# A change to a kernel

A Trainium2 kernel in Tile for eight cores. Each change is traced through the code before it is run; then its result is given, and at the end why.

## The inputs

From the reference program:

~~~python
kernel_name = 'mk_flamingo_gated_d1_seqx_r2_1afa08'
~~~

The reference program's inputs, by name, type and shape, before any split over the cores:

~~~text
x: bfloat16 [4, 2048, 512]
ctx_1024: bfloat16 [4, 77, 512]
g_xattn: bfloat16 [1]
g_ffn: bfloat16 [1]
L0_xattn_ln_gamma: bfloat16 [512]
L0_xattn_ln_beta: bfloat16 [512]
L0_xattn_w_q: bfloat16 [512, 1024]
L0_xattn_w_kv: bfloat16 [512, 2048]
L0_xattn_w_out: bfloat16 [1024, 512]
L0_xattn_b_out: bfloat16 [512]
L0_xattn_gate: bfloat16 [1]
L0_ffn_gate_w: bfloat16 [10, 512]
L0_ffn_gate_b: bfloat16 [10]
L0_ffn_expert_w: bfloat16 [8, 512, 512]
L0_ffn_expert_b: bfloat16 [8, 512]
~~~

## The kernel

This version passes the check below. Lines that stand in the diff are not repeated here, as marked.

~~~python
from concourse import mybir, bass
from concourse.libnrt import PhysicalAddress, get_dma_mask_from_physical, logical_to_physical_core_id
from concourse.masks import make_identity
BF = mybir.dt.bfloat16
F32 = mybir.dt.float32
ET = mybir.EngineType
ALU = mybir.AluOpType
ACTF = mybir.ActivationFunctionType
AX = mybir.AxisListType
NT = 8
D = 512
H = 16
SK = 77
E = 8
NE = 10
# ... lines 16 to 21 stand in the diff
        "ctx_1024": (("core_a", "core_b"), None, None),
    }
def _route(arm):
    dst = logical_to_physical_core_id(arm.logical - arm.logical % 8)
    pa = PhysicalAddress.from_phys(dst)
    return dict(pid=pa.pnc, routing_id=pa.rid,
                dma_engine_mask=get_dma_mask_from_physical(arm.pa.phys, dst))
def _arrivals(arm):
    base = arm.logical - arm.logical % 8
    return sum(get_dma_mask_from_physical(logical_to_physical_core_id(base + r), arm.pa.phys).bit_count()
               for r in range(1, 8))
def kernel(tc, ins, outs):
    nc = tc.nc
    xf = ins["x"][:, :, :].flatten_outer_dims()
    ctx = ins["ctx_1024"][:, :, :].flatten_outer_dims()
    wq, wkv, wout = ins["L0_xattn_w_q"], ins["L0_xattn_w_kv"], ins["L0_xattn_w_out"]
# ... lines 38 to 43 stand in the diff
        tc.tile_pool(name="dram", bufs=1, space=bass.MemoryType.DRAM) as dp,
        tc.psum_pool(name="ps_s", bufs=3) as ps_s,
        tc.psum_pool(name="ps_mm", bufs=3) as ps_mm,
        tc.psum_pool(name="ps_tr", bufs=2) as ps_tr,
    ):
        ctx_sb = cp.tile([SK, D], BF, name="ctx_sb")
        nc.sync.dma_start(out=ctx_sb[:], in_=ctx)
        x_sb = [cp.tile([128, D], BF, name=f"x{t}") for t in range(NT)]
        wkv_v = wkv[:, :].rearrange("(a p) n -> p a n", p=128)
# ... lines 53 to 61 stand in the diff
        nc.sync.dma_start(out=lnp[4:8, :], in_=ins["L0_xattn_ln_beta"][:].rearrange("(a p) -> a p", p=128))
        wq_v = wq[:, :].rearrange("(a p) n -> p a n", p=128)
        for a in range(4):
            nc.sync.dma_start(out=wk_sb[a][:], in_=wkv_v[:, a, 0:1024])
        for t in range(1, 4):
            nc.sync.dma_start(out=x_sb[t][:], in_=xf[t * 128:(t + 1) * 128, :])
        for a in range(4):
            nc.sync.dma_start(out=wq_sb[a][:], in_=wq_v[:, a, :])
        gsc = cp.tile([128, 3], BF, name="gsc")
        for i, nm in enumerate(("g_xattn", "L0_xattn_gate", "g_ffn")):
            nc.sync.dma_start(out=gsc[:, i:i + 1], in_=ins[nm][:].unsqueeze(0).to_broadcast([128, 1]))
        bo_sb = cp.tile([1, D], BF, name="bo_sb")
        nc.sync.dma_start(out=bo_sb[:], in_=ins["L0_xattn_b_out"][:].unsqueeze(0))
        gw_sb = cp.tile([NE, D], BF, name="gw_sb")
        nc.sync.dma_start(out=gw_sb[:], in_=gw[:, :])
        gbr = cp.tile([1, NE], BF, name="gbr")
# ... lines 78 to 83 stand in the diff
        for a in range(0, 8, 4):
            nc.sync.dma_start(out=wo_sb[:, a:a + 4, :], in_=wo_v[:, a:a + 4, :])
# ... lines 86 to 92 stand in the diff
        nc.gpsimd.memset(mhalf[:], -0.5)
        ones1 = cp.tile([1, 128], BF, name="ones1")
        nc.gpsimd.memset(ones1[:], 1.0)
        e80 = cp.tile([1, 128], BF, name="e80")
        nc.gpsimd.memset(e80[:], 0.0)
        nc.gpsimd.memset(e80[:, PACK - 9 * 128:PACK - 9 * 128 + 1], 1.0)
        kbd = cp.tile([128, 8, 2 * SK], BF, name="kbd")
        nc.gpsimd.memset(kbd[:], 0.0)
# ... lines 101 to 112 stand in the diff
        nc.tensor.transpose(lnT_ps[:, 0, 0:8], lnp[:, :], ident[0:8, 0:8])
        gamT = cp.tile([128, 4], F32, name="gamT")
        nc.vector.tensor_copy(gamT[:], lnT_ps[:, 0, 0:4])
        betT = cp.tile([128, 4], BF, name="betT")
        nc.vector.tensor_copy(betT[:], lnT_ps[:, 0, 4:8])
        cT_ps = tr_tile()
        for a in range(4):
# ... lines 120 to 139 stand in the diff
            mv = wp.tile([128, 2], F32, name="mv", bufs=4)
            nc.vector.bn_aggr(mv[:], st[:])
# ... lines 142 to 152 stand in the diff
                for a in range(4):
                    nc.tensor.matmul(bq_ps[:, p:p + 1], lhsT=wq_sb[a][:, p * 128:(p + 1) * 128], rhs=betT[:, a:a + 1],
# ... lines 155 to 327 stand in the diff
~~~

## The check

Each version is built for the chip and then run in the instruction-level simulator with its race detector on. The run must end, and the outputs must be finite and agree with the reference within bounds. A version can fail by a data race, a semaphore race, a deadlock, NaN or inf, wrong values, a read of memory that it has not written, or a refusal by the build. The simulator fills memory that was never written with NaN and refuses most reads of bytes that still belong to an earlier tile. Tile gives a tile its slot at its first write; tiles of one tag take their slots in the order in which the code first writes them, while other ready work may be reordered; a deadlock over slots is found when the kernel is built.

## Change 1, to the kernel above

~~~diff
--- before.py
+++ after.py
@@ -16,6 +16,13 @@
 PACK = H * SK
 NB = 10
 EPS = 1e-5
+NS = 6
+CAP = NS * 128
+NSLOT = (2 * CAP - E) // 128 + E
+DUMP = E * CAP
+GDUMP = NSLOT * 128
+I32 = mybir.dt.int32
+U32 = mybir.dt.uint32
 def input_shard_spec():
     return {
         "x": (("core_a", "core_b"), "hbm", None),
@@ -38,6 +45,7 @@
     ew, eb = ins["L0_ffn_expert_w"], ins["L0_ffn_expert_b"]
     gw, gb = ins["L0_ffn_gate_w"], ins["L0_ffn_gate_b"]
     outf = outs[0][:, :, :].flatten_outer_dims()
+    Sync = mybir.DependencyInfo(mybir.DependencyClass.Sync, mybir.DependencyReason.DATA)
     with (
         tc.sbuf_pool(name="const", bufs=1) as cp,
         tc.sbuf_pool(name="work", bufs=2) as wp,
@@ -53,9 +61,8 @@
         wk_sb = [cp.tile([128, 1024], BF, name=f"wk{a}") for a in range(4)]
         wv_sb = [cp.tile([128, 1024], BF, name=f"wv{a}") for a in range(4)]
         wq_sb = [cp.tile([128, 1024], BF, name=f"wq{a}") for a in range(4)]
-        wqg = wq_sb
         wo_sb = cp.tile([128, 8, D], BF, name="wo_sb")
-        ew_sb = [cp.tile([128, 4, D], BF, name=f"ew{e}") for e in range(E)]
+        ew_sb = cp.tile([128, E, 4, D], BF, name="ew_sb")
         lnp = cp.tile([8, 128], BF, name="lnp")
         nc.sync.dma_start(out=x_sb[0][:], in_=xf[0:128, :])
         nc.sync.dma_start(out=lnp[0:4, :], in_=ins["L0_xattn_ln_gamma"][:].rearrange("(a p) -> a p", p=128))
@@ -78,6 +85,8 @@
         nc.sync.dma_start(out=gbr[:], in_=gb[:].unsqueeze(0))
         eb_sb = cp.tile([E, D], BF, name="eb_sb")
         nc.sync.dma_start(out=eb_sb[:], in_=eb[:, :])
+        ebr = cp.tile([1, E, D], BF, name="ebr")
+        nc.sync.dma_start(out=ebr[:], in_=eb[:, :].unsqueeze(0))
         for a in range(4):
             nc.sync.dma_start(out=wv_sb[a][:], in_=wkv_v[:, a, 1024:2048])
         wo_v = wout[:, :].rearrange("(a p) n -> p a n", p=128)
@@ -86,7 +95,7 @@
         for t in range(4, NT):
             nc.sync.dma_start(out=x_sb[t][:], in_=xf[t * 128:(t + 1) * 128, :])
         for e in range(E):
-            nc.sync.dma_start(out=ew_sb[e][:], in_=ew[e, :, :].rearrange("(a p) n -> p a n", p=128))
+            nc.sync.dma_start(out=ew_sb[:, e, :, :], in_=ew[e, :, :].rearrange("(a p) n -> p a n", p=128))
         ident = cp.tile([128, 128], BF, name="ident")
         make_identity(nc, ident[:])
         mhalf = cp.tile([128, 1], F32, name="mhalf")
@@ -101,12 +110,44 @@
         VW_PAD = 128 + 2 * SK + 128
         vbd = cp.tile([128, 8, VW_PAD], BF, name="vbd")
         nc.gpsimd.memset(vbd[:], 0.0)
+        P_bufs = [cp.tile([128, NB * 128], BF, name=f"P{i}") for i in range(2)]
+        for i in range(2):
+            nc.gpsimd.memset(P_bufs[i][:, PACK:], 0.0)
+            nc.gpsimd.memset(P_bufs[i][:, PACK:PACK + 1], 1.0)
+        onesb = cp.tile([128, 128], BF, name="onesb")
+        nc.gpsimd.memset(onesb[:], 1.0)
+        tri = cp.tile([128, 128], BF, name="tri")
+        nc.gpsimd.affine_select(out=tri[:], in_=onesb[:], pattern=[[1, 128]], compare_op=ALU.is_gt,
+                                fill=0.0, base=0, channel_multiplier=-1)
+        iota10 = cp.tile([128, NE], F32, name="iota10")
+        nc.gpsimd.iota(iota10[:], [[1, NE]], base=0, channel_multiplier=0, allow_small_or_imprecise_dtypes=True)
+        ebase = cp.tile([128, E], F32, name="ebase")
+        nc.gpsimd.iota(ebase[:], [[CAP, E]], base=0, channel_multiplier=0, allow_small_or_imprecise_dtypes=True)
+        k128 = cp.tile([1, NS], F32, name="k128")
+        nc.gpsimd.iota(k128[:], [[128, NS]], base=0, channel_multiplier=0, allow_small_or_imprecise_dtypes=True)
+        siota = cp.tile([1, NSLOT], F32, name="siota")
+        nc.gpsimd.iota(siota[:], [[1, NSLOT]], base=0, channel_multiplier=0, allow_small_or_imprecise_dtypes=True)
+        ones8 = cp.tile([1, E], F32, name="ones8")
+        nc.gpsimd.memset(ones8[:], 1.0)
+        ones1f = cp.tile([1, 128], F32, name="ones1f")
+        nc.gpsimd.memset(ones1f[:], 1.0)
+        zrow = cp.tile([128, D], BF, name="zrow")
+        nc.gpsimd.memset(zrow[:], 0.0)
+        pos = [cp.tile([128, NE], F32, name=f"pos{t}") for t in range(NS)]
+        for t in range(NS):
+            nc.gpsimd.memset(pos[t][:, E:], 1.0e6)
+        eew = [cp.tile([128, 2], F32, name=f"eew{t}") for t in range(NT)]
+        for t in range(NT):
+            nc.gpsimd.memset(eew[t][:], 1.0)
         th = cp.tile([128, 3], F32, name="th")
         nc.scalar.activation(th[:], gsc[:], ACTF.Tanh)
         t1 = cp.tile([128, 1], F32, name="t1")
         nc.vector.tensor_tensor(t1[:], th[:, 0:1], th[:, 1:2], ALU.mult)
-        def tr_tile():
-            return ps_tr.tile([128, 8, 128], BF, name="tr")
+        xs_d = dp.tile([DUMP + 128, D], BF, name="xs_d")
+        ys_d = dp.tile([GDUMP + 128, D], BF, name="ys_d")
+        nc.sync.dma_start(out=ys_d[GDUMP:, :], in_=zrow[:])
+        def tr_tile(shape=(128, 8, 128), dt=BF):
+            return ps_tr.tile(list(shape), dt, name="tr")
         def mm_tile():
             return ps_mm.tile([128, D], F32, name="mm")
         lnT_ps = tr_tile()
@@ -120,20 +161,24 @@
             nc.tensor.transpose(cT_ps[:, a, 0:SK], ctx_sb[:, a * 128:(a + 1) * 128], ident[0:SK, 0:SK])
         ctxT = cp.tile([128, 4, SK], BF, name="ctxT")
         nc.vector.tensor_copy(ctxT[:], cT_ps[:, 0:4, 0:SK])
-        for p in range(8):
-            kp = mm_tile()
-            for a in range(4):
-                nc.tensor.matmul(kp[:, 0:SK], lhsT=wk_sb[a][:, p * 128:(p + 1) * 128], rhs=ctxT[:, a, :],
-                                 start=(a == 0), stop=(a == 3))
-            nc.scalar.mul(kbd[0:64, p, 0:SK], kp[0:64, 0:SK], 0.125)
-            nc.vector.tensor_scalar(kbd[64:128, p, SK:2 * SK], kp[64:128, 0:SK], 0.125, None, ALU.mult)
         xT = [cp.tile([128, 4, 512], BF, name=f"xT{h}") for h in range(2)]
+        qT = [cp.tile([128, 8, 512], BF, name=f"qT{h}") for h in range(2)]
+        bq = cp.tile([128, 8], F32, name="bq")
+        vw = [cp.tile([128, D], BF, name=f"vw{b}") for b in range(NB)]
+        gwT = cp.tile([128, 4, NE], BF, name="gwT")
         def rstd_of(var_ap, eps2, scl):
             v2 = wp.tile([128, 1], F32, name="v2", bufs=4)
             nc.gpsimd.tensor_scalar(v2[:], var_ap, scl, eps2, ALU.mult, ALU.add)
             r = wp.tile([128, 1], F32, name="rstd", bufs=4)
             nc.gpsimd.tensor_tensor(r[:], v2[:], mhalf[:], ALU.pow)
             return r
+        def prep_k(p):
+            kp = mm_tile()
+            for a in range(4):
+                nc.tensor.matmul(kp[:, 0:SK], lhsT=wk_sb[a][:, p * 128:(p + 1) * 128], rhs=ctxT[:, a, :],
+                                 start=(a == 0), stop=(a == 3))
+            nc.scalar.mul(kbd[0:64, p, 0:SK], kp[0:64, 0:SK], 0.125)
+            nc.vector.tensor_scalar(kbd[64:128, p, SK:2 * SK], kp[64:128, 0:SK], 0.125, None, ALU.mult)
         def ln1(t):
             st = wp.tile([128, 6], F32, name="st", bufs=4)
             nc.vector.bn_stats(st[:], x_sb[t][:])
@@ -142,11 +187,12 @@
             r = rstd_of(mv[:, 1:2], EPS * EPS, 1.0 + EPS)
             xn = wp.tile([128, D], BF, name="xn", bufs=3)
             nc.vector.tensor_scalar(xn[:], x_sb[t][:], mv[:, 0:1], r[:], ALU.subtract, ALU.mult)
+            return xn
+        def ln1_t(t, xn):
             tp = tr_tile()
             for a in range(4):
                 nc.tensor.transpose(tp[:, a, :], xn[:, a * 128:(a + 1) * 128], ident[:])
             nc.scalar.copy(xT[t // 4][:, :, (t % 4) * 128:(t % 4 + 1) * 128], tp[:, 0:4, :])
-        bq = cp.tile([128, 8], F32, name="bq")
         def prep_wq():
             bq_ps = mm_tile()
             for p in range(8):
@@ -155,173 +201,387 @@
                                      start=(a == 0), stop=(a == 3))
             nc.vector.tensor_copy(bq[:], bq_ps[:, 0:8])
             for a in range(4):
-                nc.vector.tensor_scalar(wqg[a][:], wq_sb[a][:], gamT[:, a:a + 1], None, ALU.mult)
-        qT = [cp.tile([128, 8, 512], BF, name=f"qT{h}") for h in range(2)]
-        def qproj(h):
-            for p in range(8):
-                qp = mm_tile()
-                for a in range(4):
-                    nc.tensor.matmul(qp[:], lhsT=wqg[a][:, p * 128:(p + 1) * 128], rhs=xT[h][:, a, :],
-                                     start=(a == 0), stop=(a == 3))
-                nc.scalar.activation(qT[h][:, p, :], qp[:], ACTF.Identity, bias=bq[:, p:p + 1])
-        vw = [cp.tile([128, D], BF, name=f"vw{b}") for b in range(NB)]
-        def prep_v():
-            for p in range(8):
-                vp = mm_tile()
-                for a in range(4):
-                    nc.tensor.matmul(vp[:, 0:SK], lhsT=wv_sb[a][:, p * 128:(p + 1) * 128], rhs=ctxT[:, a, :],
-                                     start=(a == 0), stop=(a == 3))
-                nc.scalar.copy(vbd[0:64, p, 128:128 + SK], vp[0:64, 0:SK])
-                nc.vector.tensor_copy(vbd[64:128, p, 128 + SK:128 + 2 * SK], vp[64:128, 0:SK])
-            for b in range(NB):
-                lo, hi = b * 128, min((b + 1) * 128, PACK)
-                pairs = [p for p in range(8) if p * 2 * SK < hi and (p + 1) * 2 * SK > lo]
-                vwp = mm_tile()
-                for i, p in enumerate(pairs):
-                    off = 128 + lo - p * 2 * SK
-                    w = min(128, VW_PAD - off)
-                    last = i == len(pairs) - 1 and b != NB - 1
-                    nc.tensor.matmul(vwp[:], lhsT=vbd[:, p, off:off + 128], rhs=wo_sb[:, p, :],
-                                     start=(i == 0), stop=last)
-                if b == NB - 1:
-                    nc.tensor.matmul(vwp[:], lhsT=e80[:], rhs=bo_sb[:], start=False, stop=True)
-                if b % 2:
-                    nc.scalar.activation(vw[b][:], vwp[:], ACTF.Copy, scale=t1[:])
-                else:
-                    nc.vector.tensor_scalar(vw[b][:], vwp[:], t1[:], None, ALU.mult)
-        gwT = cp.tile([128, 4, NE], BF, name="gwT")
+                nc.vector.tensor_scalar(wq_sb[a][:], wq_sb[a][:], gamT[:, a:a + 1], None, ALU.mult)
+        def qproj(h, p):
+            qp = mm_tile()
+            for a in range(4):
+                nc.tensor.matmul(qp[:], lhsT=wq_sb[a][:, p * 128:(p + 1) * 128], rhs=xT[h][:, a, :],
+                                 start=(a == 0), stop=(a == 3))
+            nc.scalar.activation(qT[h][:, p, :], qp[:], ACTF.Identity, bias=bq[:, p:p + 1])
+        def prep_v(p):
+            vp = mm_tile()
+            for a in range(4):
+                nc.tensor.matmul(vp[:, 0:SK], lhsT=wv_sb[a][:, p * 128:(p + 1) * 128], rhs=ctxT[:, a, :],
+                                 start=(a == 0), stop=(a == 3))
+            nc.scalar.copy(vbd[0:64, p, 128:128 + SK], vp[0:64, 0:SK])
+            nc.vector.tensor_copy(vbd[64:128, p, 128 + SK:128 + 2 * SK], vp[64:128, 0:SK])
+        def prep_vw(b):
+            lo, hi = b * 128, min((b + 1) * 128, PACK)
+            pairs = [p for p in range(8) if p * 2 * SK < hi and (p + 1) * 2 * SK > lo]
+            vwp = mm_tile()
+            for i, p in enumerate(pairs):
+                off = 128 + lo - p * 2 * SK
+                last = i == len(pairs) - 1 and b != NB - 1
+                nc.tensor.matmul(vwp[:], lhsT=vbd[:, p, off:off + 128], rhs=wo_sb[:, p, :],
+                                 start=(i == 0), stop=last)
+            if b == NB - 1:
+                nc.tensor.matmul(vwp[:], lhsT=e80[:], rhs=bo_sb[:], start=False, stop=True)
+            if b % 2:
+                nc.scalar.activation(vw[b][:], vwp[:], ACTF.Copy, scale=t1[:])
+            else:
+                nc.vector.tensor_scalar(vw[b][:], vwp[:], t1[:], None, ALU.mult)
         def prep_gate():
             gp = tr_tile()
             for a in range(4):
                 nc.tensor.transpose(gp[:, a, 0:NE], gw_sb[:, a * 128:(a + 1) * 128], ident[0:NE, 0:NE])
             nc.vector.tensor_copy(gwT[:], gp[:, 0:4, 0:NE])
         BANKS = [(0, 3), (3, 6), (6, 8)]
-        P_bufs = [cp.tile([128, PACK + 1], BF, name=f"P{i}") for i in range(2)]
-        for i in range(2):
-            nc.gpsimd.memset(P_bufs[i][:, PACK:PACK + 1], 1.0)
-        def attention(t):
+        st_ = [dict() for _ in range(NT)]
+        def att_scores(t):
             h, tt = t // 4, (t % 4) * 128
-            S = wp.tile([128, PACK], F32, name="S")
-            nm = wp.tile([128, H], F32, name="nm")
-            P = P_bufs[t % 2]
-            sm = wp.tile([128, H], F32, name="sm")
+            z = st_[t]
+            z["nm"] = wp.tile([128, H], BF, name="nm")
+            z["sm"] = wp.tile([128, H], F32, name="sm")
+            z["sp"] = []
             for (p0, p1) in BANKS:
-                sp = ps_s.tile([128, 3, 2 * SK], F32, name="sp")
                 n = p1 - p0
+                sp = ps_s.tile([128, 3 * 2 * SK], F32, name="sp")
+                z["sp"].append(sp)
                 for p in range(p0, p1):
-                    nc.tensor.matmul(sp[:, p - p0, :], lhsT=qT[h][:, p, tt:tt + 128], rhs=kbd[:, p, :],
-                                     start=True, stop=True)
-                spv = sp[:, 0:n, :].rearrange("q a (b k) -> q (a b) k", k=SK)
-                hs = slice(2 * p0, 2 * p1)
-                cs = slice(2 * p0 * SK, 2 * p1 * SK)
-                nc.vector.tensor_reduce(nm[:, hs], spv, AX.X, ALU.max, negate=True)
-                nc.vector.tensor_tensor(S[:, cs].rearrange("q (h k) -> q h k", k=SK), spv,
-                                        nm[:, hs].unsqueeze(2).to_broadcast([128, 2 * n, SK]), ALU.add)
-                Pu = wp.tile([128, 6 * SK], BF, name="Pu", bufs=4)
-                pw = 2 * n * SK
-                nc.scalar.activation(Pu[:, 0:pw], S[:, cs], ACTF.Exp)
-                nc.vector.tensor_reduce(sm[:, hs], Pu[:, 0:pw].rearrange("q (h k) -> q h k", k=SK), AX.X, ALU.add)
-                nc.vector.reciprocal(sm[:, hs], sm[:, hs])
-                nc.gpsimd.tensor_tensor(P[:, cs].rearrange("q (h k) -> q h k", k=SK),
-                                        Pu[:, 0:pw].rearrange("q (h k) -> q h k", k=SK),
-                                        sm[:, hs].unsqueeze(2).to_broadcast([128, 2 * n, SK]), ALU.mult)
-            pT = wp.tile([128, NB, 128], BF, name="pT")
-            for b0, b1 in ((0, 5), (5, 10)):
+                    nc.tensor.matmul(sp[:, (p - p0) * 2 * SK:(p - p0 + 1) * 2 * SK], lhsT=qT[h][:, p, tt:tt + 128],
+                                     rhs=kbd[:, p, :], start=(p == p0), stop=(p == p1 - 1))
+                nc.vector.tensor_reduce(z["nm"][:, 2 * p0:2 * p1],
+                                        sp[:, 0:n * 2 * SK].rearrange("q (h k) -> q h k", k=SK),
+                                        AX.X, ALU.max, negate=True)
+        def att_exp(t, i):
+            z = st_[t]
+            p0, p1 = BANKS[i]
+            n = 2 * (p1 - p0)
+            sp = z["sp"][i]
+            nc.tensor.matmul(sp[:, 0:n * SK], lhsT=ident[:],
+                             rhs=z["nm"][:, 2 * p0:2 * p1].unsqueeze(2).to_broadcast([128, n, SK]),
+                             start=False, stop=True, skip_group_check=True)
+            Pu = wp.tile([128, 6 * SK], BF, name="Pu", bufs=4)
+            z.setdefault("Pu", []).append(Pu)
+            nc.scalar.activation(Pu[:, 0:n * SK], sp[:, 0:n * SK], ACTF.Exp)
+        def att_norm(t, i):
+            z = st_[t]
+            p0, p1 = BANKS[i]
+            n = 2 * (p1 - p0)
+            Pv = z["Pu"][i][:, 0:n * SK].rearrange("q (h k) -> q h k", k=SK)
+            smv = z["sm"][:, 2 * p0:2 * p1]
+            nc.vector.tensor_reduce(smv, Pv, AX.X, ALU.add)
+            nc.vector.reciprocal(smv, smv)
+            nc.gpsimd.tensor_tensor(P_bufs[t % 2][:, 2 * p0 * SK:2 * p1 * SK].rearrange("q (h k) -> q h k", k=SK),
+                                    Pv, smv.unsqueeze(2).to_broadcast([128, n, SK]), ALU.mult)
+        def att_pt(t):
+            z = st_[t]
+            z["pT"] = wp.tile([128, NB, 128], BF, name="pT")
+            for b0 in (0, 5):
                 tp = tr_tile()
-                for b in range(b0, b1):
-                    w = min(128, PACK + 1 - b * 128)
-                    nc.tensor.transpose(tp[0:w, b - b0, :], P[:, b * 128:b * 128 + w], ident[:])
-                full = b1 if b1 < NB else b1 - 1
-                nc.scalar.copy(pT[:, b0:full, :], tp[:, 0:full - b0, :])
-                if full < b1:
-                    nc.scalar.copy(pT[0:w, full, :], tp[0:w, full - b0, :])
-            op = mm_tile()
-            for b in range(NB):
-                w = min(128, PACK + 1 - b * 128)
-                nc.tensor.matmul(op[:], lhsT=pT[0:w, b, :], rhs=vw[b][0:w, :], start=(b == 0), stop=(b == NB - 1))
-            x1 = wp.tile([128, D], F32, name="x1", bufs=3)
-            nc.vector.tensor_tensor(x1[:], op[:], x_sb[t][:], ALU.add)
-            return x1
-        def ffn(t, x1, y):
+                for b in range(b0, b0 + 5):
+                    nc.tensor.transpose(tp[:, b - b0, :], P_bufs[t % 2][:, b * 128:(b + 1) * 128], ident[:])
+                nc.scalar.copy(z["pT"][:, b0:b0 + 5, :], tp[:, 0:5, :])
+        def att_pv(t, b0, b1):
+            z = st_[t]
+            if b0 == 0:
+                z["op"] = mm_tile()
+            for b in range(b0, b1):
+                nc.tensor.matmul(z["op"][:], lhsT=z["pT"][:, b, :], rhs=vw[b][:], start=(b == 0), stop=(b == NB - 1))
+        x1s = [cp.tile([128, D], F32, name=f"xr{t}") for t in range(NT)]
+        def ln2_stats(t):
+            z = st_[t]
+            x1 = x1s[t]
+            nc.vector.tensor_tensor(x1[:], z["op"][:], x_sb[t][:], ALU.add)
             st = wp.tile([128, 6], F32, name="st2", bufs=2)
             nc.vector.bn_stats(st[:], x1[:])
             mv = wp.tile([128, 2], F32, name="mv2", bufs=2)
             nc.vector.bn_aggr(mv[:], st[:])
-            r = rstd_of(mv[:, 1:2], EPS, 1.0)
-            xn = wp.tile([128, D], BF, name="xn2", bufs=2)
-            nc.vector.tensor_scalar(xn[:], x1[:], mv[:, 0:1], r[:], ALU.subtract, ALU.mult)
+            z["mv"], z["r"] = mv, rstd_of(mv[:, 1:2], EPS, 1.0)
+        def ln2_norm(t):
+            z = st_[t]
+            xn = wp.tile([128, D], BF, name="xn2", bufs=3)
+            nc.vector.tensor_scalar(xn[:], x1s[t][:], z["mv"][:, 0:1], z["r"][:], ALU.subtract, ALU.mult)
+            z["xn"] = xn
+        def ln2_t(t):
+            z = st_[t]
             tp = tr_tile()
             for a in range(4):
-                nc.tensor.transpose(tp[:, a, :], xn[:, a * 128:(a + 1) * 128], ident[:])
+                nc.tensor.transpose(tp[:, a, :], z["xn"][:, a * 128:(a + 1) * 128], ident[:])
             xnT = wp.tile([128, 4, 128], BF, name="xnT", bufs=3)
             nc.scalar.copy(xnT[:], tp[:, 0:4, :])
-            lp = mm_tile()
-            for a in range(4):
-                nc.tensor.matmul(lp[:, 0:NE], lhsT=xnT[:, a, :], rhs=gwT[:, a, :], start=(a == 0), stop=False)
-            nc.tensor.matmul(lp[:, 0:NE], lhsT=ones1[:], rhs=gbr[:], start=False, stop=True)
+            z["xnT"] = xnT
+        def gate(t):
+            z = st_[t]
+            lp = tr_tile([128, NE], F32)
+            for a in range(4):
+                nc.tensor.matmul(lp[:], lhsT=z["xnT"][:, a, :], rhs=gwT[:, a, :], start=(a == 0), stop=False)
+            nc.tensor.matmul(lp[:], lhsT=ones1[:], rhs=gbr[:], start=False, stop=True)
             lg = wp.tile([128, NE], F32, name="lg")
-            nc.vector.tensor_copy(lg[:], lp[:, 0:NE])
+            nc.vector.tensor_copy(lg[:], lp[:])
             m8 = wp.tile([128, 8], F32, name="m8")
+            i8 = wp.tile([128, 8], U32, name="i8")
             nc.vector.max(m8[:], lg[:])
-            nm1 = wp.tile([128, 1], F32, name="nm1")
-            nc.vector.tensor_scalar(nm1[:], m8[:, 0:1], -1.0, None, ALU.mult)
-            ex = wp.tile([128, NE], F32, name="ex")
-            nc.scalar.activation(ex[:], lg[:], ACTF.Exp, bias=nm1[:])
-            cw = wp.tile([128, E], F32, name="cw", bufs=3)
+            nc.vector.max_index(i8[:], m8[:], lg[:])
+            idf = wp.tile([128, 2], F32, name="idf")
+            nc.vector.tensor_copy(idf[:], i8[:, 0:2])
+            mk = [wp.tile([128, NE], F32, name=f"mk{k}", bufs=(NS if t < NS else 1) if False else NT) for k in range(2)]
+            for k in range(2):
+                nc.vector.tensor_scalar(mk[k][:], iota10[:], idf[:, k:k + 1], None, ALU.is_equal)
+            z["mk"] = mk
+            z["m8"], z["idf"] = m8, idf
+        selsum = [cp.tile([128, E], BF, name=f"selsum{t}") for t in range(NS)]
+        def rank(t):
+            z = st_[t]
+            sel = wp.tile([128, E], BF, name="sel")
+            nc.vector.tensor_tensor(sel[:], z["mk"][0][:, 0:E], z["mk"][1][:, 0:E], ALU.add)
+            rp = tr_tile([128, E], F32)
+            nc.tensor.matmul(rp[:], lhsT=tri[:], rhs=sel[:], start=True, stop=(t == 0))
+            if t:
+                nc.tensor.matmul(rp[:], lhsT=onesb[:], rhs=selsum[t - 1][:], start=False, stop=True)
+                nc.gpsimd.tensor_tensor(selsum[t][:], selsum[t - 1][:], sel[:], ALU.add)
+            else:
+                nc.gpsimd.tensor_copy(selsum[t][:], sel[:])
+            z["rp"] = rp
+        def slots_of(z, base, dst):
+            sf = wp.tile([128, 2], F32, name="sf")
+            jk = wp.tile([128, NE], F32, name="jk")
+            for k in range(2):
+                nc.vector.scalar_tensor_tensor(jk[:], base[:], 1.0, z["mk"][k][:], ALU.mult, ALU.mult,
+                                               accum_out=sf[:, k:k + 1])
+                nc.vector.tensor_copy(dst[k][:], sf[:, k:k + 1])
+            return sf
+        scatters = []
+        def scatter(t):
+            z = st_[t]
+            nc.vector.tensor_tensor(pos[t][:, 0:E], z["rp"][:], ebase[:], ALU.add)
+            sid = [wp.tile([128, 1], I32, name=f"sid{k}") for k in range(2)]
+            slots_of(z, pos[t], sid)
+            for k in range(2):
+                ins_ = nc.gpsimd.indirect_dma_start(
+                    out=xs_d[0:DUMP, :], out_offset=bass.IndirectOffsetOnAxis(ap=sid[k][:], axis=0),
+                    in_=z["xn"][:], in_offset=None, bounds_check=DUMP - 1, oob_is_err=False)
+                for o in scatters:
+                    tc.declare_no_dep(ins_.ins, o.ins, reason="distinct rows")
+                scatters.append(ins_)
+        def weights(t):
+            z = st_[t]
+            m8 = z["m8"]
+            dd = wp.tile([128, 1], F32, name="dd")
+            nc.vector.tensor_tensor(dd[:], m8[:, 1:2], m8[:, 0:1], ALU.subtract)
+            nc.scalar.activation(eew[t][:, 1:2], dd[:], ACTF.Exp)
             den = wp.tile([128, 1], F32, name="den")
-            nc.vector.scalar_tensor_tensor(cw[:], lg[:, 0:E], m8[:, 1:2], ex[:, 0:E], ALU.is_ge, ALU.mult, accum_out=den[:])
+            nc.vector.scalar_tensor_tensor(eew[t][:], z["idf"][:], float(E), eew[t][:], ALU.is_lt, ALU.mult, accum_out=den[:])
             nc.vector.tensor_scalar(den[:], den[:], 1e-30, None, ALU.max)
             nc.vector.reciprocal(den[:], den[:])
-            nc.vector.tensor_scalar(cw[:], cw[:], den[:], th[:, 2:3], ALU.mult, ALU.mult)
+            nc.vector.tensor_scalar(eew[t][:], eew[t][:], den[:], th[:, 2:3], ALU.mult, ALU.mult)
+        slot = {}
+        def slot_table():
+            cps = tr_tile([1, E], F32)
+            nc.tensor.matmul(cps[:], lhsT=onesb[:, 0:1], rhs=selsum[NS - 1][:], start=True, stop=True)
+            cnt = cp.tile([1, E], F32, name="cnt")
+            nc.vector.tensor_copy(cnt[:], cps[:])
+            g1 = cp.tile([1, E, NS], F32, name="g1")
+            nc.vector.tensor_tensor(g1[:], cnt[:].unsqueeze(2).to_broadcast([1, E, NS]),
+                                    k128[:].unsqueeze(1).to_broadcast([1, E, NS]), ALU.is_gt)
+            til = cp.tile([1, E], F32, name="til")
+            nc.vector.tensor_reduce(til[:], g1[:], AX.X, ALU.add)
+            cum = cp.tile([1, E], F32, name="cum")
+            nc.vector.tensor_tensor_scan(cum[:], ones8[:], til[:], 0.0, ALU.mult, ALU.add)
+            cmp_ = cp.tile([1, NSLOT, E], F32, name="cmp_")
+            nc.vector.tensor_tensor(cmp_[:], cum[:].unsqueeze(1).to_broadcast([1, NSLOT, E]),
+                                    siota[:].unsqueeze(2).to_broadcast([1, NSLOT, E]), ALU.is_le)
+            es = cp.tile([1, NSLOT], F32, name="es")
+            nc.vector.tensor_reduce(es[:], cmp_[:], AX.X, ALU.add)
+            nc.vector.tensor_tensor(cmp_[:], cmp_[:], til[:].unsqueeze(1).to_broadcast([1, NSLOT, E]), ALU.mult)
+            of = cp.tile([1, NSLOT], F32, name="of")
+            nc.vector.tensor_reduce(of[:], cmp_[:], AX.X, ALU.add)
+            nc.vector.tensor_tensor(of[:], siota[:], of[:], ALU.subtract)
+            nc.vector.tensor_scalar(of[:], of[:], 128.0, None, ALU.mult)
+            nc.vector.scalar_tensor_tensor(of[:], es[:], float(CAP), of[:], ALU.mult, ALU.add)
+            nc.vector.tensor_scalar(of[:], of[:], float(DUMP), None, ALU.min)
+            offi = cp.tile([1, NSLOT], I32, name="offi")
+            nc.vector.tensor_copy(offi[:], of[:])
+            nc.vector.tensor_scalar(es[:], es[:], float(E - 1), None, ALU.min)
+            ei = cp.tile([1, NSLOT], I32, name="ei")
+            nc.vector.tensor_copy(ei[:], es[:])
+            slot["off"], slot["e"] = offi, ei
+            ex = cp.tile([1, E], F32, name="ex")
+            nc.vector.tensor_tensor(ex[:], cum[:], til[:], ALU.subtract)
+            nc.vector.tensor_scalar(ex[:], ex[:], 128.0, None, ALU.mult)
+            bps = tr_tile([128, E], F32)
+            nc.tensor.matmul(bps[:], lhsT=ones1f[:], rhs=ex[:], start=True, stop=True)
+            gb_ = cp.tile([128, E], F32, name="gbase")
+            nc.vector.tensor_tensor(gb_[:], bps[:], ebase[:], ALU.subtract)
+            slot["gbase"] = gb_
+        gidx = {}
+        def gather_idx(t):
+            gp_ = wp.tile([128, NE], F32, name="gp_")
+            nc.gpsimd.memset(gp_[:, E:], float(GDUMP))
+            nc.vector.tensor_tensor(gp_[:, 0:E], pos[t][:, 0:E], slot["gbase"][:], ALU.add)
+            gidx[t] = [cp.tile([128, 1], I32, name=f"gid{t}_{k}") for k in range(2)]
+            slots_of(st_[t], gp_, gidx[t])
+        xst = {}
+        def slot_load(s):
+            off = nc.sync.value_load(slot["off"][0:1, s:s + 1], min_val=0, max_val=DUMP)
+            xs = wp.tile([128, D], BF, name="xs", bufs=5)
+            ld = nc.sync.dma_start(out=xs[:], in_=xs_d[bass.ds(off, 128), :])
+            for o in scatters:
+                tc.add_manual_dep(ld.ins, o.ins.name, Sync, reason="scattered rows")
+            xst[s] = xs
+        xsT = {}
+        def slot_t(s):
+            tp = tr_tile()
+            for a in range(4):
+                nc.tensor.transpose(tp[:, a, :], xst[s][:, a * 128:(a + 1) * 128], ident[:])
+            xsT[s] = wp.tile([128, 4, 128], BF, name="xsT", bufs=3)
+            (nc.scalar.copy if s % 2 else nc.vector.tensor_copy)(xsT[s][:], tp[:, 0:4, :])
+        def slot_mm(s):
+            e = nc.tensor.value_load(slot["e"][0:1, s:s + 1], min_val=0, max_val=E - 1)
+            yp = mm_tile()
+            for a in range(4):
+                nc.tensor.matmul(yp[:], lhsT=xsT[s][:, a, :], rhs=ew_sb[:, bass.ds(e, 1), a, :].rearrange("p o n -> p (o n)"),
+                                 start=(a == 0), stop=False)
+            nc.tensor.matmul(yp[:], lhsT=ones1[:], rhs=ebr[:, bass.ds(e, 1), :].rearrange("p o n -> p (o n)"),
+                             start=False, stop=True)
+            ys = wp.tile([128, D], BF, name="ys", bufs=4)
+            if s % 2:
+                nc.vector.tensor_copy(ys[:], yp[:])
+            else:
+                nc.scalar.copy(ys[:], yp[:])
+            nc.sync.dma_start(out=ys_d[s * 128:(s + 1) * 128, :], in_=ys[:])
+        y_sb = x_sb
+        gath = {}
+        def gather(t):
+            gath[t] = []
+            for k in range(2):
+                g = wp.tile([128, D], BF, name="gy", bufs=6)
+                nc.gpsimd.indirect_dma_start(out=g[:], out_offset=None, in_=ys_d[:, :],
+                                             in_offset=bass.IndirectOffsetOnAxis(ap=gidx[t][k][:], axis=0),
+                                             bounds_check=GDUMP + 127, oob_is_err=False)
+                gath[t].append(g)
+        def combine(t):
+            x1 = x1s[t]
+            nc.vector.scalar_tensor_tensor(x1[:], gath[t][0][:], eew[t][:, 0:1], x1[:], ALU.mult, ALU.add)
+            nc.vector.scalar_tensor_tensor(y_sb[t][:], gath[t][1][:], eew[t][:, 1:2], x1[:], ALU.mult, ALU.add)
+        def dense_w(t):
+            z = st_[t]
+            cw = cp.tile([128, E], F32, name=f"cw{t}")
+            nc.vector.tensor_scalar(cw[:], z["mk"][0][:, 0:E], eew[t][:, 0:1], None, ALU.mult)
+            nc.vector.scalar_tensor_tensor(cw[:], z["mk"][1][:, 0:E], eew[t][:, 1:2], cw[:], ALU.mult, ALU.add)
+            z["cw"] = cw
             cb = wp.tile([128, E], BF, name="cb")
             nc.vector.tensor_copy(cb[:], cw[:])
+            z["cb"] = cb
+        def dense_b(t):
+            z = st_[t]
             cT_p = tr_tile()
-            nc.tensor.transpose(cT_p[0:E, 0, :], cb[:], ident[:])
+            nc.tensor.transpose(cT_p[0:E, 0, :], z["cb"][:], ident[:])
             cT = wp.tile([E, 128], BF, name="cT")
             nc.vector.tensor_copy(cT[:], cT_p[0:E, 0, :])
             bp = mm_tile()
             nc.tensor.matmul(bp[:], lhsT=cT[:], rhs=eb_sb[:], start=True, stop=True)
-            acc = wp.tile([128, D], F32, name="acc")
-            nc.vector.tensor_tensor(acc[:], bp[:], x1[:], ALU.add)
-            zs = None
-            for e in range(E):
-                fp = mm_tile()
-                for a in range(4):
-                    nc.tensor.matmul(fp[:], lhsT=xnT[:, a, :], rhs=ew_sb[e][:, a, :], start=(a == 0), stop=(a == 3))
-                if e % 2 == 0:
-                    z = wp.tile([128, D], F32, name="z", bufs=3)
-                    nc.scalar.activation(z[:], fp[:], ACTF.Copy, scale=cw[:, e:e + 1])
-                    if zs is not None:
-                        nc.gpsimd.tensor_tensor(z[:], z[:], zs[:], ALU.add)
-                    zs = z
+            nc.vector.tensor_tensor(x1s[t][:], bp[:], x1s[t][:], ALU.add)
+        def dense_e(t, e):
+            z = st_[t]
+            fp = mm_tile()
+            for a in range(4):
+                nc.tensor.matmul(fp[:], lhsT=z["xnT"][:, a, :], rhs=ew_sb[:, e, a, :], start=(a == 0), stop=(a == 3))
+            dst = y_sb[t] if e == E - 1 else x1s[t]
+            nc.vector.scalar_tensor_tensor(dst[:], fp[:], z["cw"][:, e:e + 1], x1s[t][:], ALU.mult, ALU.add)
+        recv = [dp.tile([128, 7, D], BF, name=f"recv{t}") if t < NS else cp.tile([128, 7, D], BF, name=f"recv{t}") for t in range(NT)]
+        out_v = outf.rearrange("(r c p) d -> c p r d", r=8, p=128)
+        def send(cc, t, first):
+            for arm in tc.SwitchCoreId([ET.Pool, ET.SP], n=128):
+                rank_ = arm.logical % 8
+                if rank_:
+                    cc.remote_dma(recv[t][:, rank_ - 1, :], y_sb[t][:], remote_sem=cc.sems[t], **_route(arm))
                 else:
-                    nc.vector.scalar_tensor_tensor(acc[:], fp[:], cw[:, e:e + 1], acc[:], ALU.mult, ALU.add)
-            nc.vector.tensor_tensor(y[:], acc[:], zs[:], ALU.add)
-        for t in range(4):
-            ln1(t)
-        prep_wq()
-        qproj(0)
-        prep_v()
-        prep_gate()
-        y_sb = x_sb
-        recv = [dp.tile([128, 7, D], BF, name=f"recv{t}") if t < 4 else cp.tile([128, 7, D], BF, name=f"recv{t}") for t in range(NT)]
-        out_v = outf.rearrange("(r c p) d -> c p r d", r=8, p=128)
+                    if first:
+                        cc.wait_entry_barrier(synchronizes=[])
+                    cc.wait_inc(cc.sems[t], _arrivals(arm), acquire=[recv[t][:]])
+                    nc.sync.dma_start(out=outf[t * 128:(t + 1) * 128, :], in_=y_sb[t][:])
+                    nc.sync.dma_start(out=out_v[t][:, 1:, :], in_=recv[t][:])
         with tc.collective(replica_groups=[list(range(8))], shared_outs=[r[:] for r in recv], sems=NT) as cc:
-            for t in range(NT):
-                if t == 2:
-                    for u in range(4, NT):
-                        ln1(u)
-                if t == 3:
-                    qproj(1)
-                x1 = attention(t)
-                ffn(t, x1, y_sb[t])
-                for arm in tc.SwitchCoreId([ET.Pool, ET.SP], n=128):
-                    rank = arm.logical % 8
-                    if rank:
-                        cc.remote_dma(recv[t][:, rank - 1, :], y_sb[t][:], remote_sem=cc.sems[t], **_route(arm))
-                    else:
-                        if t == 0:
-                            cc.wait_entry_barrier(synchronizes=[])
-                        cc.wait_inc(cc.sems[t], _arrivals(arm), acquire=[recv[t][:]])
-                        nc.sync.dma_start(out=outf[t * 128:(t + 1) * 128, :], in_=y_sb[t][:])
-                        nc.sync.dma_start(out=out_v[t][:, 1:, :], in_=recv[t][:])
+            with tc.manual_schedule(engines={ET.PE, ET.DVE, ET.Activation, ET.Pool}):
+                for p in range(8):
+                    prep_k(p)
+                    if p % 2 == 1:
+                        t = p // 2
+                        xn = ln1(t)
+                        ln1_t(t, xn)
+                prep_wq()
+                for p in range(8):
+                    qproj(0, p)
+                prep_gate()
+                for t in range(NT + 2):
+                    if t < NT:
+                        att_scores(t)
+                    if t == 0:
+                        for p in range(8):
+                            prep_v(p)
+                    u = t - 1
+                    if 0 <= u < NT:
+                        att_pv(u, 0, 5)
+                    if t < NT:
+                        att_exp(t, 0)
+                        att_exp(t, 1)
+                    if 0 <= u < NT:
+                        att_pv(u, 5, NB)
+                    if t < NT:
+                        att_exp(t, 2)
+                    if 0 <= u < NT:
+                        ln2_stats(u)
+                    if t == 0:
+                        for b in range(NB):
+                            prep_vw(b)
+                    if t < NT:
+                        att_norm(t, 0)
+                        att_norm(t, 1)
+                    if 0 <= u < NT:
+                        ln2_norm(u)
+                    if t < NT:
+                        att_norm(t, 2)
+                    if t in (0, 1):
+                        for w in range(2):
+                            xn = ln1(4 + 2 * t + w)
+                            ln1_t(4 + 2 * t + w, xn)
+                    if t in (2, 3):
+                        for p in range(4):
+                            qproj(1, 4 * (t - 2) + p)
+                    if 0 <= u < NT:
+                        ln2_t(u)
+                        gate(u)
+                    if t < NT:
+                        att_pt(t)
+                    if 0 <= u < NS:
+                        rank(u)
+                        scatter(u)
+                    if 0 <= u < NT:
+                        weights(u)
+                    if u == NS - 1:
+                        slot_table()
+                        for s in range(NSLOT):
+                            slot_load(s)
+                    if NS <= u < NT:
+                        dense_w(u)
+                        dense_b(u)
+                for t in range(NS):
+                    gather_idx(t)
+                slot_t(0)
+                for s in range(NSLOT):
+                    if s + 1 < NSLOT:
+                        slot_t(s + 1)
+                    slot_mm(s)
+                for t in range(NS):
+                    gather(t)
+                unit = 0
+                for t in range(NS, NT):
+                    for e in range(E):
+                        dense_e(t, e)
+                        if unit >= 4 and unit % 2 == 0 and (unit - 4) // 2 < NS:
+                            c = (unit - 4) // 2
+                            combine(c)
+                            send(cc, c, c == 0)
+                        unit += 1
+                    send(cc, t, False)
~~~

### Trace

1. Hunks in order.
 - Constants: NS=6, CAP=768, NSLOT=(1536-8)//128+8=19, DUMP=6144, GDUMP=2432.
 - `ew_sb` becomes one tile; `ebr`, `onesb`, `tri`, iotas, `pos`, `eew` and `zrow` are new; `P_bufs` widen to 1280 columns.
 - DRAM tiles `xs_d` (6272 rows) and `ys_d` (2560 rows) appear.
 - PSUM tag "tr" takes several shapes; attention keeps scores in "sp" and adds the negated max by matmul.
 - FFN: tokens of t=0..5 are scattered by expert into `xs_d`, reloaded as 19 slots, multiplied, stored to `ys_d`, gathered and combined; t=6,7 stay dense.
 - PE, DVE, Activation and Pool run under `manual_schedule`; sends are interleaved with dense work.

2. Does SBUF hold it?
 - Const, each tile rounded to 32 bytes: ctx and x 9216; wk/wv/wq 24576; wo 8192; ew 32768; lnp through eb 3392; ebr 8192; ident through e80 800; kbd, vbd, P 14144; onesb through zrow 2304; pos, eew, th, t1, gamT, betT, ctxT 1408; xT, qT, bq, vw, gwT 34944; xr 16384; selsum and slot-table tiles 1536; gid and cw 448; SBUF recv 14336. Sum 172640.
 - Work: the four-buffer statistics 512; xn 3072; nm and sm 192; Pu 3712; pT 5120; st2 and mv2 128; xn2 and xnT 6144; lg, m8, i8, idf 320; mk 1024; sel, sf, jk, sid, dd, den, gp_ 640; xs 5120; xsT 3072; ys 4096; gy 6144; cb and cT 576. Sum 39872.
 - The total is 212512 bytes. The Trainium skill's SBUF page gives about 208 KiB usable, so only a few hundred bytes remain. It fits on this count, narrowly. PSUM is 3+3+2=8 banks.

3. Does the score accumulation keep its partial sums? The first matmul has `start=(p == p0)`, the others start False on disjoint columns. `att_exp` adds `ident` times the broadcast `nm` with start=False over 462 columns, one bank. By the skill's PSUM page, the first clears the bank's bits, the others overwrite clear columns, and the late matmul adds where bits are set. It waits for the DVE max through `nm`. The bf16 rounding of the maximum cancels on division by `sm`.

4. Are the padded P columns and V blocks sound? `P_bufs[i][:, PACK:]` is zeroed, then column 1232 is set to 1. For b=9, lo=1152 and p=7, off is 202, ending at 330 of 410. The bias row is 1232-1152=80, where `e80` holds its one. All 128 columns are written before the transpose.

5. Can slots deadlock under the fixed order? `gather(0..5)` takes 12 "gy" tiles over 6 slots. Gather 3 waits for `combine(0)`, which is DVE work after `dense_e(6,0..4)`. That work needs PE and the finished gather 0, not a later Pool instruction. `combine(1)` and `combine(2)` likewise use gathers already issued. The sends follow on Pool. "xs" has 5 slots for 19 loads; the transposes free them in order. No cycle appears.

6. Are routing and ranks right?
 - `tri[k,m]` is 1 for m>k, so `rp` counts earlier rows choosing that expert; `selsum[t - 1]` adds earlier tiles, and its entries are at most 6, exact in bf16.
 - An index is e*768+rank, with rank below 768. Null experts 8 and 9 read 1e6 from `pos` and are dropped by `bounds_check=DUMP - 1`.
 - Rows are distinct, which supports `declare_no_dep`. Whether the race detector compares whole patterns is not printed; this stays a possible fault.

7. Does the slot table match? `cum` is the inclusive tile count. `es` counts finished experts and `of` their tiles, so the offset is es*768+(s-of)*128. Past the last tile es=8 gives at least 6144, clamped to DUMP. `gbase` maps expert row to compact row. A null pick gets GDUMP, whose rows `ys_d[GDUMP:, :]` were filled from `zrow`.

8. Who writes every row that `slot_load` reads? The load is `xs_d[bass.ds(off, 128), :]`, always 128 rows.
 - The only writers of `xs_d` are the indirect scatters, into `out=xs_d[0:DUMP, :]` at chosen rows. No line fills `xs_d`; `zrow` goes to `ys_d` only.
 - Example: an expert with 150 tokens has two tiles. Its second slot starts at e*768+128, reads 128 rows, and 22 were written. The other 106 never were.
 - An unused slot reads rows 6144 to 6271. No scatter can reach those, because its bound is 6143.
 - All 19 slots filled with no partial tile would need 2432 tokens, but at most 1536 assignments exist. So never-written rows are read for any routing.

9. Where do those values go? The rows hold NaN by the stated fill. `slot_t` transposes them, ACT or DVE copies them into `xsT`, and `slot_mm` multiplies them. If the transpose passes data through, a NaN row stays one column of `xsT` and one row of `yp`, and then of `ys_d`. Gather indices reach only valid rows or GDUMP, so the final outputs could remain finite. If the transpose is evaluated as `in.T @ identity`, as the skill's TensorE page writes it, NaN times zero spreads across the whole tile and valid tokens become NaN. Under either reading NaN passes through PSUM, `xsT`, `yp` and `ys`; the code has no masking line.

10. Remaining places.
 - Weights: `eew` is [1, exp(m2-m1)], masked by index below 8, normalised and scaled by the tanh gate, equal to the old form.
 - Dense tiles: `mk` has 8 buffers and `xnT` 3, so t=6 and 7 survive until `dense_e`. `x1s` updates in place and the last expert writes `y_sb`.
 - Loads order after scatters through `add_manual_dep` with Sync; gathers read `ys_d` after its stores, by the tracked tile.
 - Register use by 19 `value_load` calls on SP and on PE depends on the builder and is left open.

11. Weighing. Arithmetic, banks and slot order close. Certain on every schedule is the read of unwritten `xs_d` rows in step 8, which puts NaN into the transposes and matmuls. Second, only possible, is a race report over the undeclared-order scatters. A pass remains conceivable if NaN rows stay confined and only outputs are inspected. The forecast is failure by NaN on the way, first met in the expert slots.

Verdict before the run: it produces NaN or inf (chance of passing: 36 in 100).

### Result

The version produced NaN or inf.

~~~text
concourse.bass_interp.WorkerFailure: Worker process crashed during simulation: 1 (exit code 1), 2 (exit code 1), 3 (exit code 1), 4 (exit code 1), 5 (exit code 1), 6 (exit code 1), 7 (exit code 1), 8 (exit code 1)
Worker 1 raised bass_rust.NonfiniteError: xs_d_254 has 56320 nan elements, 85.9375%
(The other workers' errors are in this exception's `raised`, and on stderr.)
~~~

## Trying a fix

Steps 8 and 9 found it. The message's 56320 elements are 110 rows of 512, and 85.9375% makes the access 128 rows: one `slot_load` tile of `xs_d` with 18 scattered rows. The repair must write every `xs_d` row, 6144 to 6271 included, before the first scatter.

~~~diff
--- before.py
+++ after.py
@@ -147,4 +147,6 @@
         ys_d = dp.tile([GDUMP + 128, D], BF, name="ys_d")
         nc.sync.dma_start(out=ys_d[GDUMP:, :], in_=zrow[:])
+        for i in range(DUMP // 128 + 1):
+            nc.sync.dma_start(out=xs_d[i * 128:(i + 1) * 128, :], in_=zrow[:])
         def tr_tile(shape=(128, 8, 128), dt=BF):
             return ps_tr.tile(list(shape), dt, name="tr")
~~~

The 49 fills cover all 6272 rows, so each padded row becomes zero and yields only an expert bias that no gather index names. The first scatter waits for the overlapping fills, and later scatters follow it on Pool in the fixed order. No SBUF is added. What remains is a race report over the scatters declared independent, or a fault in the gathers or sends that the NaN hid; a pass is more likely. Chance of passing: 74 in 100.

The patched version passed the check.

The run confirms that the 49 fills cure the unwritten read and that the check finds no second fault behind it; the patched version was not run on a chip. It keeps the whole change. It adds an order: the scatters now come after the fills of rows that they write, and the fills stand in the SP code after the expert weight loads. The printed code shows no other place to mend, since `ys_d` is written whole.

## Why change 1 failed

The check decides it: memory never written is NaN, and a DMA load of never-written bf16 DRAM rows fails whether or not the result is used. Before the change the FFN took its rows from `xnT`, all 128 columns of it written on chip. The only DRAM tiles of the printed code were the `recv` tiles, whose seven parts are each written by a sender before the whole tile is read.

Output rows of the filler rows in `ys_d` are never gathered: valid picks name written rows, null picks name `GDUMP`, which is zeroed. What the filler rows would hold on a chip is not shown here, and whether a NaN among them would spread through the transposes into valid rows is not run.

The trace in hindsight. The forecast was right, and step 8 decided it. One count is false. Step 3 says `nm` is added "over 462 columns": that holds for the first two banks, but `(6, 8)` has 4 heads, so 308. The SBUF sum of 212512 recounts exactly, and the run shows that the build accepted it. Step 9's spread through transposes is not run, since the message names `xs_d` itself. Step 11's conceivable pass, "if NaN rows stay confined and only outputs are inspected", was not open: the check itself fails the load of `xs_d` rows that the version has not written. Step 6's doubt over `declare_no_dep` and step 10's over registers rested on unprinted behaviour; the patched version leaves those lines alone and passes the simulator, which settles nothing about a chip.

To carry over. When a change packs routed rows into fixed 128-row blocks in DRAM and reloads whole blocks, check that every row of a partial or unused block is written before the load, not only the rows later used.
